# A change to a kernel

A Trainium2 kernel in raw Bass. Each change is traced through the code before it is run; then its result is given, and at the end why.

## The inputs

From the reference program:

~~~python
kernel_name = 'mk_metaformer_d1_conv_nhwc256_r4_9af472'
~~~

The reference program's inputs, by name, type and shape:

~~~text
x: float32 [2, 32, 32, 64]
L0_conv_W_prep: float32 [64, 1280]
L0_conv_b_prep: float32 [1280]
L0_conv_intrinsic: float32 [8, 15, 15, 65]
L0_conv_W_fin: float32 [256, 64]
L0_conv_b_fin: float32 [64]
L0_ffn_Wr: float32 [64, 8]
L0_ffn_br: float32 [8]
L0_ffn_ln_g: float32 [8, 64]
L0_ffn_ln_b: float32 [8, 64]
L0_ffn_W1: float32 [8, 64, 256]
L0_ffn_b1: float32 [8, 256]
L0_ffn_W2: float32 [8, 256, 64]
L0_ffn_b2: float32 [8, 64]
~~~

## The kernel

This version passes the check below. Parts that the changes do not touch are left out, as marked.

~~~python
from contextlib import ExitStack
import concourse.bass as bass
from concourse import mybir
F32 = mybir.dt.float32
F32R = mybir.dt.float32r
I32 = mybir.dt.int32
BF16 = mybir.dt.bfloat16
ALU = mybir.AluOpType
ACT = mybir.ActivationFunctionType
AX = mybir.AxisListType
P = 128
C = 64
NH, HD = 8, 32
WH = 8
WT = WH * WH
NW = 32
NPAIR = NW // 2
NG = NPAIR // 4
TOK = NW * WT
SIDE = 2 * WH - 1
NREL = SIDE * SIDE
NE, HID = 8, 256
EPS_C, EPS_T, EPS_S = 1e-6, 1e-5, 1e-5
QN, Q, K_, KM, V = range(5)
LAG = 16
# ... lines 26 to 43 stand in the diff
        plan += [(u, b, r) for u, b, r in pe_steps(step)]
    return plan
# ... lines 46 to 57 stand in the diff
        s.append((("ss", (t - 2) // 4), 4, 1))
    def late(lag, *uses):
        j, r = divmod(t - lag, 4)
# ... lines 61 to 67 stand in the diff
    s += late(10, (("on", 0), 7), (("on", 1), 6)) + late(15, (("lg",), 6))
    product = [(("e", u - 1), 5 - (u - 1) % 2, 1)] if 1 <= u <= 4 * NG else []
    gates = [(("gb", u - 1), 7, 1)] if 1 <= u <= 4 * NG else []
    s += product + gates if u < 4 * NG else gates + product
    return s + late(11, (("y",), 6)) + late(6, (("st",), 6)) + late(14, (("x2",), 6)) + late(LAG + 5, (("out",), 6))
def metaformer_kernel(nc, x, W_prep, b_prep, rel, rel0, W_fin, b_fin, Wr, br, ln_g, ln_b, W1, b1,
                      W2, b2, out):
    before, at_fill, at_drain = {}, {}, {}
    fills, drains = [0] * 8, [0] * 8
    open_part = {}
    for use, bank, readers in make_plan():
        if readers == 0:
            if bank not in open_part:
                open_part[bank] = drains[bank]
            before[use] = (bank, open_part[bank])
            continue
        before[use] = (bank, open_part.pop(bank, drains[bank]))
# ... lines 85 to 87 left out
    with ExitStack() as ctx:
        sem = lambda name: ctx.enter_context(nc.semaphore(name))
        bank_filled = [sem(f"bank{b}_filled") for b in range(8)]
        bank_drained = [sem(f"bank{b}_drained") for b in range(8)]
        PS = [ctx.enter_context(nc.psum_tensor(f"PS{b}", [P, 512], F32)) for b in range(8)]
        def filled(*use):
            return bank_filled[at_fill[use][0]], at_fill[use][1]
        def drained(*use):
            return bank_drained[at_drain[use][0]], at_drain[use][1]
# ... lines 97 to 108 left out
        XR = sb("XR", [P, NPAIR, C])
        W2s = sb("W2s", [P, 16, C])
        XF = sb("XF", [P, NW, WT])
# ... lines 112 to 124 left out
        LNG = sb("LNG", [P, NE])
        LNB = sb("LNB", [P, NE])
# ... lines 127 to 129 left out
        MV = sb("MV", [P, NPAIR, 2])
        RZ = sb("RZ", [P, 3, NG, 4])
        NHALF = sb("NHALF", [P, 32])
        BNS = sb("BNS", [P, 4, 6])
# ... lines 134 to 141 left out
        late = [cursor[0]]
        TMG = sb("TMG", [P, 16, 512])
        WS = sb("WS", [C, 1024], at=sq_at)
        WT_ = sb("WT_", [P, 4, 2, 2, C], at=sq_at)
        REL = sb("REL", [P, 2, 2, NREL], at=sq_at)
        RB = sb("RB", [P, NREL], at=sq_at)
        TAM = sb("TAM", [P, SLOT, SIDE, SIDE], at=sq_at)
        BPS = sb("BPS", [P, SLOT], at=sq_at)
        VE = sb("VE", [P, NPAIR], at=sq_at)
        RS = sb("RS", [P, NPAIR], at=sq_at)
        RA = sb("RA", [P, NPAIR], at=sq_at)
        BNX = sb("BNX", [P, NPAIR, 6], at=sq_at)
        WARM = sb("WARM", [P, 1], at=sq_at)
        NB = sb("NB", [P, NPAIR], at=sq_at)
# ... lines 156 to 164 left out
        PX = sb("PX", [P, 4, NE], at=late)
        M1 = sb("M1", [P, 4], at=late)
        AR = sb("AR", [P, 4, NE], at=late)
        PG = [sb(f"PG{n}", [P, 4, NE], at=late) for n in range(2)]
# ... lines 169 to 171 left out
        PR = sb("PR", [P, 4, NE], at=late)
# ... lines 173 to 177 left out
        BV = [sb(f"BV{n}", [P, 2, 4, 2, HD + 1]) for n in range(4)]
        early, w_at = [cursor[0]], [cursor[0]]
        XN = sb("XN", [P, NPAIR, 2, C], at=early)
        TAN = sb("TAN", [P, SLOT, SIDE, SIDE], at=early)
        AT = sb("AT", [P, SLOT, C], at=early)
# ... lines 183 to 197 left out
        lnb_in = sem("lnb_in")
        b1_in = sem("b1_in")
        reln_in = sem("reln_in")
        relm_in = sem("relm_in")
        rel0_in = sem("rel0_in")
        small_in = sem("small_in")
        moved_out = sem("moved_out")
        hop_added = sem("hop_added")
        moved_in = sem("moved_in")
        w1r_in = sem("w1r_in")
        result_out = sem("result_out")
        dve_step = sem("dve_step")
# ... lines 210 to 215 stand in the diff
        rsc_ready = sem("rsc_ready")
        rz_ready = sem("rz_ready")
        bp_in = sem("bp_in")
# ... lines 219 to 225 stand in the diff
        wrr_ready = sem("wrr_ready")
        z2_ready = sem("z2_ready")
        x2hi_ready = sem("x2hi_ready")
        arg_ready = sem("arg_ready")
        tanh_ready = sem("tanh_ready")
        gates_ready = sem("gates_ready")
        gates_wide = sem("gates_wide")
# ... lines 233 to 238 left out
        def twice(x):
            return x.unsqueeze(1).to_broadcast([P, 2, C])
        block = ctx.enter_context(nc.Block())
        @block.sync
        def _(sp):
            for j in range(2):
                sp.dma_start(XR[:, 4 * j:4 * j + 4, :], x[:, 4 * j:4 * j + 4, :]).then_inc(x_in[j], 16)
            sp.dma_start(WS[:, :], W_prep[:, 0:V * 256]).then_inc(wprep_in, 16)
            sp.dma_start(REL[:, 1, :, :], rel[:, 1, :, :]).then_inc(relm_in, 16)
            sp.dma_start(REL[:, 0, :, :], rel[:, 0, :, :]).then_inc(reln_in, 16)
# ... lines 249 to 259 left out
            for tile in range(16):
                sp.wait_ge(*drained("m", tile))
                sp.dma_start(moved[P * tile:P * tile + P, :], TMG[:, tile, :]).then_inc(moved_out, 16)
            sp.wait_ge(moved_out, 16 * 16)
            rows = moved.rearrange("(i w) f -> i w f", w=NW)
            for k in range(NPAIR // 2):
# ... lines 266 to 268 left out
            sp.wait_ge(*filled("score", NPAIR // 2 - 1))
            for half in range(2):
                if half:
                    sp.wait_ge(w1l_ready, 4)
                for d in range(2):
                    sp.dma_start(W1R[d * C:d * C + C, :, :], W1[:, 4 * half:4 * half + 4, :]).then_inc(w1r_in, 16)
            for j in range(NG):
# ... lines 276 to 282 stand in the diff
            def step(ins):
                n[0] += 1
                ins.then_inc(pool_step, 1)
                pool.wait_ge(pool_step, n[0])
# ... lines 287 to 297 stand in the diff
            step(pool.memset(CEN[0:C, 0:C], -1.0 / WT))
            step(pool.memset(CEN[C:P, C:P], -1.0 / WT))
# ... lines 300 to 320 stand in the diff
            step(pool.memset(ONES2[:, :], 0.0))
            step(pool.memset(ONES2[0:C, 0:1], 1.0))
            step(pool.memset(ONES2[C:P, 1:2], 1.0))
            step(pool.memset(TRI[:, :, :], 1.0))
            pool.affine_select(out=TRI[:, :, :], in_=TRI[:, :, :], compare_op=ALU.is_gt, fill=0.0, base=0,
                               pattern=[[1, NE], [-1, NE]], channel_multiplier=0).then_inc(consts_ready, 1)
            for m, v in enumerate(BV):
                step(pool.memset(v[:, :, :, :, :], 0.0))
                step(pool.memset(v[0:C, :, :, 0, HD:HD + 1], 1.0))
                pool.memset(v[C:P, :, :, 1, HD:HD + 1], 1.0).then_inc(bv_zeroed, 1)
# ... lines 331 to 337 stand in the diff
                                ALU.add).then_inc(hop_added, 1)
            def widen(j, ep):
                if j >= 1:
                    pool.wait_ge(*filled("gb", 4 * j - 4 + ep))
                G.tensor_copy(PW[:, ep, :, :, :], PG[j % 2][:, :, 2 * ep:2 * ep + 2].unsqueeze(3)
                              .to_broadcast([P, 4, 2, C])).then_inc(gates_wide, 1)
            for t in range(NPAIR + 13):
                j, r = divmod(t - 6, 4)
                if r == 0 and 0 <= j < NG:
                    pool.wait_ge(*drained("st", j))
                    vb = VB[:, :, :, :].rearrange("p q h g -> p (q h g)")
                    step(G.tensor_scalar(vb, vb, 0.0, 1.0 / (WT - 1), ALU.max, ALU.mult))
                    step(G.tensor_scalar(vb, vb, EPS_S, None, ALU.add))
                    if j >= 1:
                        pool.wait_ge(on_ready, 4 * j)
                    G.tensor_tensor(RSC[:, :, :, :].rearrange("p q h g -> p (q h g)"), vb, NHALF[:, :],
                                    ALU.pow).then_inc(rsc_ready, 1)
                j, r = divmod(t - 16, 4)
                if r == 0 and 0 <= j < NG:
                    if j == 0:
                        pool.wait_ge(*drained("score", NPAIR - 1))
                    pool.wait_ge(gates_ready, j + 1)
                    widen(j, 0)
                j, r = divmod(t - 12, 4)
                if r == 0 and 0 <= j < NG:
# ... lines 363 to 365 left out
                    work = RZ[:, 2, j, :]
                    step(G.tensor_scalar(work, v, EPS_T, None, ALU.add))
                    G.tensor_tensor(r1, work, NHALF[:, 0:4], ALU.pow).then_inc(rz_ready, 1)
# ... lines 369 to 372 left out
                    G.tensor_tensor(r2, work, NHALF[:, 0:4], ALU.pow).then_inc(rz_ready, 1)
                    pool.wait_ge(rz_ready, 3 * j + 2)
                    G.tensor_tensor(work, work, r2, ALU.mult).then_inc(rz_ready, 1)
# ... lines 376 to 381 left out
        def _(pe):
            def begin(*use):
                bank, count = before[use]
                if count:
                    pe.wait_ge(bank_drained[bank], count)
                return PS[bank]
            def end(ins, *use):
                ins.then_inc(bank_filled[at_fill[use][0]], 1)
            def shift_bias():
                begin("b1", 0)
                begin("b1", 1)
                for e in range(4):
                    for c in range(2):
                        for r in range(2):
                            rows = slice(C * r, C * r + C)
                            m = nc.tensor.matmul(PS[4 + r][:, 2 * e + c:2 * e + c + 1],
                                                 W1E[rows, e * HID + c * P:e * HID + c * P + P],
                                                 LNB[rows, 4 * r + e:4 * r + e + 1], start=True, stop=True)
                            if (e, c) == (3, 1):
                                end(m, "b1", r)
            def weights():
# ... lines 403 to 415 stand in the diff
                for g in range(2):
                    for h in range(4):
                        rows = slice(HD * h, HD * h + HD)
                        ps = begin(kind, h) if g == 0 else PS[before[(kind, h)][0]]
                        m = nc.tensor.matmul(ps[:, g * NREL:g * NREL + NREL],
                                             WT_[rows, KM if n else QN, g, :, :].rearrange("p d c -> p (d c)"),
                                             REL[rows, n, g, :], start=True, stop=(n == 1))
                        if n == 1 and g == 1:
                            end(m, kind, h)
                    for h in range(4 if n == 0 else 0):
                        rows = slice(HD * h, HD * h + 2)
                        ps = PS[before[(kind, h)][0]]
                        m = nc.tensor.matmul(ps[:, g * NREL:g * NREL + NREL], SEL[rows, g, :], RB[rows, :],
                                             start=False, stop=True)
                        if g == 1:
                            end(m, kind, h)
            def products():
                for g in range(2):
                    for h in range(4):
                        rows = slice(HD * h, HD * h + HD)
                        ps = begin("a", h) if g == 0 else PS[4 + h]
                        m = nc.tensor.matmul(ps[:, g * C:g * C + C], WT_[rows, Q, g, :, :].rearrange("p d c -> p (d c)"),
# ... lines 438 to 440 left out
            def pattern(kind, m):
                mem = TAM if kind == "m" else TAN
                for r in range(2):
                    begin(kind, 2 * m + r)
                for u in range(4):
                    for r in range(2):
                        token = 4 * (2 * m + r) + u
                        ty, tx = divmod(token, WH)
                        rows = slice(C * r, C * r + C)
                        window = mem[rows, :, WH - 1 - ty:2 * WH - 1 - ty, WH - 1 - tx:2 * WH - 1 - tx]
                        last = nc.tensor.matmul(PS[before[(kind, 2 * m + r)][0]][32 * u:32 * u + 32, :],
                                                XF[rows, :, token], window, start=True, stop=True)
                        if u == 3:
                            end(last, kind, 2 * m + r)
            def mixed_keys(m):
                for r in range(2):
                    begin("yk", 2 * m + r)
                for a in range(2):
                    for r in range(2):
                        part, slot = divmod(2 * m + r, SLOT)
# ... lines 461 to 463 left out
                        last = nc.tensor.matmul(PS[bank][C * a:C * a + C, :], AT[rows, slot, :],
# ... lines 465 to 467 left out
            def turned(tile):
                pe.wait_ge(*drained("n", tile))
# ... lines 470 to 480 left out
            def values(t):
                for a in range(2):
                    begin("v", t + a)
                for b in range(2):
                    for g in range(2):
                        for a in range(2):
                            rows = slice(C * a, C * a + C)
                            lo = (2 * (t + a) + b) * WT
                            m = nc.tensor.matmul(PS[6 + a][C * g:C * g + C, b * P:b * P + P], XC[rows, lo:lo + WT],
# ... lines 490 to 492 left out
            def scores(t):
                for n in range(SLOT * (t // 8), SLOT * (t // 8) + SLOT):
                    pe.wait_ge(*drained("yk", n))
                for a in range(2):
                    begin("score", t + a)
                for b in range(2):
                    for g in range(2):
                        for a in range(2):
                            rows = slice(C * a, C * a + C)
                            dst = PS[a][C * g:C * g + C, :].rearrange("p (h b o) -> p h b o", h=4, b=2)[:, :, b, :]
                            m = nc.tensor.matmul(dst, XF[rows, 2 * (t + a) + b, :],
                                                 Y[rows, 4 * g:4 * g + 4, t // 2, C * b:C * b + C],
                                                 start=True, stop=True)
# ... lines 506 to 547 stand in the diff
                centred(j)
# ... lines 549 to 554 stand in the diff
            values(0)
            scores(0)
            for tile in range(16):
                turned(tile)
            def weighted(t):
                pe.wait_ge(*drained("score", t))
                pe.wait_ge(*drained("v", t))
# ... lines 562 to 585 left out
            def down(u):
                ep = u % 4
                ps = begin("e", u)
                for c in range(2):
                    pe.wait_ge(*drained("h", 4 * u + 2 * c))
                    pe.wait_ge(*drained("h", 4 * u + 2 * c + 1))
# ... lines 592 to 596 left out
            for t in range(LAG + 4 * NG + 2):
                for use, _, _ in pe_steps(t):
# ... lines 599 to 613 left out
                    elif kind == "st":
                        pe.wait_ge(*drained("ss", a))
# ... lines 616 to 629 left out
                    elif kind == "y":
                        if a == 0:
                            pe.wait_ge(small_in, 16 * N_SMALL)
                        pe.wait_ge(*drained("on", a, 1))
# ... lines 634 to 639 left out
                    elif kind == "lg":
                        if a == 0:
                            pe.wait_ge(wrr_ready, 1)
                        pe.wait_ge(*drained("x2", a))
                        ps = begin("lg", a)
                        for q in range(4):
                            lo = (4 * a + q) * P
# ... lines 647 to 656 left out
                    elif kind == "gb":
                        pe.wait_ge(gates_wide, a + 1)
# ... lines 659 to 663 left out
                    elif kind == "h":
# ... lines 665 to 667 left out
                        if a % 16 == 0:
                            pe.wait_ge(*drained("x2", a // 16))
# ... lines 670 to 672 left out
                    elif kind == "out":
                        last = a == NG - 1
                        pe.wait_ge(gate_done, 3 * a + (2 if last else 3))
                        ps = begin("out", a)
                        for src in [AC[a % 2], GM] if last else [AC[a % 2]]:
                            if src is GM:
                                pe.wait_ge(*drained("e", 4 * NG - 1))
# ... lines 680 to 687 left out
        def copy_table(engine, copy, kind, h):
            engine.wait_ge(*filled(kind, h))
            bank = before[(kind, h)][0]
            src = PS[bank][:, 0:2 * NREL].rearrange("p (g r) -> p g r", g=2)
            if kind == "tn":
                src = src[:, :, ::-1]
            if kind == "tn":
                dst = TAN[:, 2 * h:2 * h + 2, :, :].rearrange("p g y x -> p g (y x)")
            else:
                dst = TAM[:, :, :, :].rearrange("p (g h) y x -> p g h (y x)", g=2)[:, :, h, :]
            copy(dst, src).then_inc(bank_drained[bank], 1)
        def copy_moved(engine, copy, tile):
            b = before[("m", tile)][0]
            engine.wait_ge(*filled("m", tile))
            copy(TMG[:, tile, :], PS[b][:, :]).then_inc(bank_drained[b], 1)
        def store_turn(engine, copy, tile):
            b = before[("n", tile)][0]
            engine.wait_ge(*filled("n", tile))
            copy(TNT[:, tile, :], PS[b][:, :]).then_inc(bank_drained[b], 1)
        def store_keys(engine, copy, n):
            part, slot = divmod(n, SLOT)
            bank = before[("yk", n)][0]
            engine.wait_ge(*filled("yk", n))
            copy(Y[:, slot, 4 * part:4 * part + 4, :].rearrange("p k o -> p (k o)"), PS[bank][:, :])\
                .then_inc(bank_drained[bank], 1)
        @block.scalar
        def _(act):
            A = nc.scalar.activation
# ... lines 716 to 748 stand in the diff
                          PS[4 + h][:, 0:P].rearrange("p (g c) -> p g c", g=2),
# ... lines 750 to 763 stand in the diff
                else:
                    act.wait_ge(*filled("o", tv - 4))
                b = 6 + tv % 2
                act.wait_ge(*filled("v", tv))
                for g in range(2):
                    last = A(BV[tv % 4][g * C:g * C + C, :, :, g, 0:HD].rearrange("p b h d -> p (b h) d"),
                             PS[b][g * C:g * C + C, 0:256].rearrange("p (n d) -> p n d", d=HD), ACT.Copy)
                last.then_inc(bank_drained[b], 1)
# ... lines 772 to 781 stand in the diff
                ep = u % 4
                c, d = divmod(r, 2)
                col = 2 * (2 * ep + d) + c
                act.wait_ge(*filled("h", n))
                if n >= 8:
                    act.wait_ge(*filled("e", u - 2))
                b = n % 4
                A(HR[n % 8][:, :], PS[b][:, :], ACT.Gelu, bias=B1P[:, col:col + 1]).then_inc(bank_drained[b], 1)
            def high_half(t):
                j, r = divmod(t - 14, 4)
                if r == 0 and 0 <= j < NG:
                    act.wait_ge(*filled("x2", j))
                    b = before[("x2", j)][0]
                    A(X2[:, 512 * j:512 * j + 512], PS[b][:, :], ACT.Copy).then_inc(x2hi_ready, 1)
            def output_transposed(t):
                j, r = divmod(t - 10, 4)
                if r == 0 and 0 <= j < NG:
                    for half in range(2):
                        act.wait_ge(*filled("on", j, half))
                        b = before[("on", j, half)][0]
                        if half == 0 and j >= 1:
                            act.wait_ge(*filled("y", j - 1))
                        A(ONT[:, 2 * half:2 * half + 2, :, :].rearrange("p q g o -> p (q g o)"), PS[b][:, :],
                          ACT.Copy).then_inc(bank_drained[b], 1)
            def router_tanh(t):
                j, r = divmod(t - 16, 4)
                if r == 0 and 0 <= j < NG:
                    act.wait_ge(arg_ready, j + 1)
                    A(PX[:, :, :], AR[:, :, :], ACT.Tanh).then_inc(tanh_ready, 1)
            for t in range(LAG + 4 * NG + 1):
                if t < NPAIR:
                    for tv in range(t + 2, min(t + 4, NPAIR)) if t % 2 == 0 else ():
                        value_copies(tv)
                    act.wait_ge(*drained("score", t))
                    A(SQ[:, t, :], SR[t % 3][:, :], ACT.Square).then_inc(sq_ready, 1)
                if 1 <= t <= NPAIR:
# ... lines 818 to 820 left out
                    act.wait_ge(*filled("o", a))
                    A(OR[:, a % 8, :, :, :].rearrange("p h w d -> p (h w d)"), PS[2 + a % 2][:, 0:264],
                      ACT.Copy).then_inc(bank_drained[2 + a % 2], 1)
                if 5 <= t and (t - 5) % 4 == 0 and (t - 5) // 4 < NG:
                    j = (t - 5) // 4
                    if j >= 1:
                        act.wait_ge(*filled("st", j - 1))
                    act.wait_ge(*filled("ss", j))
                    A(SSB[:, :], PS[4][:, :], ACT.Copy).then_inc(bank_drained[4], 1)
# ... lines 830 to 833 left out
                for e in weight_steps(t):
                    if e % 4 == 0:
                        act.wait_ge(w1r_in, 32 * (e // 4 + 1))
                    A(W1H[:, e * HID:e * HID + HID], W1R[:, e % 4, :], ACT.Copy,
                      scale=LNG[:, e:e + 1]).then_inc(w1h_ready, 1)
                u = t - LAG
                if 0 <= u < 4 * NG:
                    if u == 0:
                        act.wait_ge(*filled("score", NPAIR - 1))
                        act.wait_ge(*drained("b1", 0))
                        act.wait_ge(*drained("b1", 1))
                    for n in range(4 * u, 4 * u + 4):
                        hidden_act(n)
                if t >= LAG:
                    output_transposed(t)
                    router_tanh(t)
                if 1 <= u <= 4 * NG:
                    if u >= 3:
                        act.wait_ge(*drained("e", u - 3))
                    act.wait_ge(*filled("gb", u - 1))
                    A(GB[(u - 1) % 2][:, :], PS[7][:, :], ACT.Copy).then_inc(bank_drained[7], 1)
                if t >= LAG:
                    high_half(t)
        @block.vector
        def _(dve):
            n = [0]
            def step(ins):
                n[0] += 1
# ... lines 862 to 873 stand in the diff
                step(last)
                for q in range(4):
                    last = V_.bn_aggr(MV[:, 4 * j + q, :], BNS[:, q, :])
                return last
            def normalise(dst, xin, root, j):
                for q in range(4):
                    last = V_.tensor_scalar(dst(q), xin(q), MV[:, 4 * j + q, 0:1], root(q), ALU.subtract, ALU.mult)
                return last
            for j in range(NG):
# ... lines 883 to 916 stand in the diff
                dve.wait_ge(*filled("xc", j))
                V_.tensor_copy(XC[:, 512 * j:512 * j + 512], PS[j][:, :]).then_inc(bank_drained[j], 1)
            dve.wait_ge(b1_in, 16)
            for r in range(2):
# ... lines 921 to 936 stand in the diff
                j, r = divmod(t - 6, 4)
                if r == 0 and 0 <= j < NG:
                    q0 = (4 * j) % 8
                    dve.wait_ge(*drained("o", 4 * j + 3))
                    sums = OR[:, q0:q0 + 4, :, :, HD].rearrange("p q h w -> p q (h w)")
                    step(V_.scalar_tensor_tensor(out=VA[:, :, :, :].rearrange("p q h w -> p q (h w)"), in0=sums,
                                                 scalar=-1.0 / WT, in1=sums, op0=ALU.mult, op1=ALU.mult))
                    if j >= 1:
                        dve.wait_ge(rsc_ready, j)
                    dve.wait_ge(*filled("st", j))
                    b = before[("st", j)][0]
                    ss = PS[b][:, :].rearrange("p (h q r) -> p q h r", h=4, q=4)[:, :, :, 0:2]
                    V_.tensor_tensor(VB[:, :, :, :], ss, VA[:, :, :, :], ALU.add).then_inc(bank_drained[b], 1)
            for t in range(LAG + 4 * NG + 3):
                u = t - LAG - 2
                if 0 <= u < 4 * NG:
                    j, ep = divmod(u, 4)
                    if ep == 0 and j >= 2:
                        dve.wait_ge(*filled("out", j - 2))
                    dve.wait_ge(*drained("gb", u))
                    dve.wait_ge(*filled("e", u))
# ... lines 958 to 963 left out
                    ins.then_inc(bank_drained[b], 1)
                    if ep and u < 4 * NG - 1:
                        dve.wait_ge(*drained("e", u))
                        V_.tensor_tensor(AC[j % 2][:, :], AC[j % 2][:, :], GM[:, :], ALU.add).then_inc(gate_done, 1)
                j, r = divmod(t - LAG - 6, 4)
                if r == 0 and 0 <= j < NG:
                    y = XR[:, 4 * j:4 * j + 4, :]
                    dve.wait_ge(*filled("out", j))
                    parts = PS[6][:, :].rearrange("p (q d c) -> p q d c", q=4, d=2)
                    step(V_.tensor_tensor(y, parts[:, :, 0, :], y, ALU.add))
                    V_.tensor_tensor(y, parts[:, :, 1, :], y, ALU.add).then_inc(bank_drained[6], 1)
                if t < NPAIR:
                    if t >= 3:
                        dve.wait_ge(*filled("o", t - 3))
                        dve.wait_ge(sq_ready, t - 2)
                    dve.wait_ge(*filled("score", t))
                    V_.tensor_tensor(SR[t % 3][:, :].rearrange("p (h b o) -> p h b o", h=4, b=2),
                                     PS[t % 2][:, :].rearrange("p (h b o) -> p h b o", h=4, b=2),
                                     SCN[:, t, :, :, :].rearrange("p b h o -> p h b o"),
                                     ALU.add).then_inc(bank_drained[t % 2], 1)
                score_variance(t)
                for e in weight_steps(t - 1):
                    dve.wait_ge(w1h_ready, e + 1)
                    cols = slice(e * HID, e * HID + HID)
                    V_.scalar_tensor_tensor(out=W1L[:, cols], in0=W1R[:, e % 4, :], scalar=LNG[:, e:e + 1],
                                            in1=W1H[:, cols].bitcast(F32), op0=ALU.mult,
                                            op1=ALU.subtract).then_inc(w1l_ready, 1)
                j, r = divmod(t - 9, 4)
                if r == 0 and 0 <= j < NG:
                    q0 = (4 * j) % 8
                    dve.wait_ge(rsc_ready, j + 1)
                    if j >= 1:
                        dve.wait_ge(*filled("on", j - 1, 0))
                        dve.wait_ge(*filled("on", j - 1, 1))
                    for q in range(4):
                        V_.tensor_tensor(ON[:, q, :, :, :].rearrange("p w h d -> p h w d"),
# ... lines 1000 to 1012 stand in the diff
                    dve.wait_ge(*filled("y", j))
                    b = before[("y", j)][0]
                    V_.tensor_tensor(x1, PS[b][:, 0:256].rearrange("p (q c) -> p q c", q=4), x1,
# ... lines 1016 to 1021 stand in the diff
                    step(normalise(lambda q: Z[:, q, :], lambda q: XR[:, 4 * j + q, :],
                                   lambda q: RZ[:, 0, j, q:q + 1], j))
                    dve.wait_ge(rz_ready, 3 * j + 2)
                    if j >= 1:
                        dve.wait_ge(*filled("x2", j - 1))
                    V_.tensor_tensor(Z2[:, :, :, :], Z[:, :, :].unsqueeze(2).to_broadcast([P, 4, 2, C]),
                                     RZ[:, 1, j, :].unsqueeze(2).unsqueeze(3).to_broadcast([P, 4, 2, C]),
                                     ALU.mult).then_inc(z2_ready, 1)
                j, r = divmod(t - 14, 4)
                if r == 0 and 0 <= j < NG:
                    dve.wait_ge(x2hi_ready, j + 1)
                    lo = X2[C:P, 512 * j:512 * j + 512]
                    b = before[("x2", j)][0]
                    V_.tensor_tensor(lo, PS[b][C:P, :], lo.bitcast(F32), ALU.subtract).then_inc(bank_drained[b], 1)
                j, r = divmod(t - 15, 4)
                if r == 0 and 0 <= j < NG:
                    dve.wait_ge(*filled("lg", j))
                    b = before[("lg", j)][0]
                    parts = PS[b][:, 0:64].rearrange("p (q k e) -> p q k e", q=4, k=2)
                    step(V_.tensor_copy(LG[:, :, :], parts[:, :, 0, :]))
                    V_.tensor_tensor(LG[:, :, :], LG[:, :, :], parts[:, :, 1, :], ALU.add)\
                        .then_inc(bank_drained[b], 1)
                    dve.wait_ge(*drained("lg", j))
# ... lines 1045 to 1100 left out
~~~

## The check

Each version is built for the chip and then run in the instruction-level simulator with its race detector on. The run must end, and the outputs must be finite and agree with the reference within bounds. A version can fail by a data race, a semaphore race, a deadlock, NaN or inf, wrong values, a read of memory that it has not written, or a refusal by the build. The simulator fills memory that was never written with NaN and refuses most reads of bytes that still belong to an earlier tile.

## Change 1, to the kernel above

~~~diff
--- before.py
+++ after.py
@@ -26,18 +26,19 @@
 SLOT = 8
 def make_plan():
     plan = [(("wt",), 6, 1)] + [(("tm", h), h, 1) for h in range(4)]
-    plan += [(("tn", h), (4, 5, 7, 6)[h], 1) for h in range(4)]
-    plan += [(("xt", j), j, 1) for j in range(NG)]
+    plan += [(("xt", j), (4, 5, 7, 0)[j], 1) for j in (0, 2, 1, 3)]
     for m in range(8):
         plan += [(("m", 2 * m + r), 2 * (m % 2) + r, 1) for r in range(2)]
-        if m == 3:
+        if m == 1:
+            plan += [(("tn", h), 4 + h, 1) for h in range(4)]
+        if m == 4:
             plan += [(("a", h), 4 + h, 1) for h in range(4)]
-    for m in range(8):
-        plan += [(("n", 2 * m + r), 2 * (m % 2) + r, 1) for r in range(2)]
     for m in range(8):
         plan += [(("yk", 2 * m + r), 4 + 2 * (m % 2) + r, 1) for r in range(2)]
     plan += [(("xc", j), j, 1) for j in range(NG)]
     plan += [(("b1", r), 4 + r, 1) for r in range(2)]
+    for m in range(8):
+        plan += [(("n", 2 * m + r), 2 * (m % 2) + r, 1) for r in range(2)]
     plan += [(("v", 0), 6, 1), (("v", 1), 7, 1), (("score", 0), 0, 1), (("score", 1), 1, 1)]
     plan += [(("s", tile), 2 + tile % 4, 1) for tile in range(16)]
     for step in range(LAG + NG * 4 + 2):
@@ -46,12 +47,12 @@
 def pe_steps(t):
     s = []
     if t < NPAIR:
-        if t % 4 == 2 and t >= 6:
-            s.append((("st", (t - 6) // 4), 5, 1))
         if t % 2 == 0:
             s += [(("score", t), 0, 1), (("score", t + 1), 1, 1)] if t else []
             if t + 2 < NPAIR:
                 s += [(("v", t + 2), 6, 1), (("v", t + 3), 7, 1)]
+    if t < LAG and t % 4 == 2 and t >= 14:
+        s.append((("x2", (t - 14) // 4), 5, 1))
     if 1 <= t <= NPAIR:
         s.append((("o", t - 1), 2 + (t - 1) % 2, 1))
     if 2 <= t <= NPAIR + 1 and (t - 2) % 4 == 3:
@@ -61,7 +62,7 @@
         return [((use[0], j) + use[1:], bank, 1) for use, bank in uses] if r == 0 and 0 <= j < NG else []
     u = t - LAG
     if u < 0:
-        return s + late(10, (("on", 0), 4), (("on", 1), 7)) + late(14, (("x2",), 5)) \
+        return s + late(10, (("on", 0), 4), (("on", 1), 7)) + late(6, (("st",), 5)) \
             + late(11, (("y",), 4)) + late(15, (("lg",), 5))
     if u < 4 * NG:
         s += [(("h", 4 * u + k), k, 1) for k in range(4)]
@@ -210,6 +211,7 @@
         pool_step = sem("pool_step")
         consts_ready = sem("consts_ready")
         bps_ready = sem("bps_ready")
+        wt_ready = sem("wt_ready")
         sel_ready = sem("sel_ready")
         bv_zeroed = sem("bv_zeroed")
         mv_ready = sem("mv_ready")
@@ -219,7 +221,8 @@
         rx_ready = sem("rx_ready")
         xn_ready = sem("xn_ready")
         xn2_ready = sem("xn2_ready")
-        xn3_ready = sem("xn3_ready")
+        mvx_ready = sem("mvx_ready")
+        rs_ready = sem("rs_ready")
         sq_ready = sem("sq_ready")
         on_ready = sem("on_ready")
         wrh_ready = sem("wrh_ready")
@@ -276,7 +279,7 @@
                 sp.wait_ge(*drained("out", j))
                 sp.dma_start(out[:, 4 * j:4 * j + 4, :], XR[:, 4 * j:4 * j + 4, :]).then_inc(result_out, 16)
             sp.wait_ge(result_out, 16 * NG)
-        NDVE = 2
+        HOPS = (1, 4, 7, 10)
         @block.gpsimd
         def _(pool):
             n = [0]
@@ -287,11 +290,6 @@
             step(pool.memset(IDN[:, :], 0.0))
             pool.affine_select(out=IDN[:, :], in_=IDN[:, :], compare_op=ALU.not_equal, fill=1.0, base=0,
                                pattern=[[-1, P]], channel_multiplier=1).then_inc(consts_ready, 1)
-            for h in range(4):
-                pool.dma_start(RB[HD * h:HD * h + 2, :], rel0.rearrange("(g h) r -> h g r", g=2)[h])\
-                    .then_inc(rel0_in, 16)
-            for r in range(2):
-                pool.dma_start(LNB[C * r:C * r + C, :], ln_b).then_inc(lnb_in, 16)
             G = nc.gpsimd
             pool.wait_ge(consts_ready, 1)
             step(pool.memset(CEN[:, :], 0.0))
@@ -300,21 +298,22 @@
             pool.tensor_tensor(CEN[:, :], CEN[:, :], IDN[:, :], ALU.add).then_inc(consts_ready, 1)
             pool.wait_ge(bp_in, 16)
             G.tensor_scalar(BPS[:, :], BP[:, 0:SLOT], 1.0 / C, None, ALU.mult).then_inc(bps_ready, 1)
+            step(pool.memset(NHALF[:, :], -0.5))
             step(G.tensor_tensor(S2[:, :], IDN[:, 0:2], IDN[:, HD:HD + 2], ALU.add))
             for h in range(2, 4):
                 step(G.tensor_tensor(S2[:, :], S2[:, :], IDN[:, HD * h:HD * h + 2], ALU.add))
             G.tensor_scalar(SEL[:, :, :], S2[:, :].unsqueeze(2).to_broadcast([P, 2, P]), 1.0 / C, None,
                             ALU.mult).then_inc(sel_ready, 1)
-            step(pool.memset(NHALF[:, :], -0.5))
-            pool.wait_ge(rx_ready, 1)
-            for q in range(12, NPAIR):
-                last = G.tensor_scalar(XN[:, q, :, :], twice(XR[:, q, :]), RS[:, q:q + 1], NB[:, q:q + 1],
-                                       ALU.mult, ALU.add)
-            last.then_inc(xn3_ready, 1)
+            for part, cols in enumerate((slice(0, 12), slice(12, NPAIR))):
+                pool.wait_ge(mvx_ready, part + 1)
+                step(G.tensor_scalar(VE[:, cols], MV[:, cols, 1], 0.0, EPS_C, ALU.max, ALU.add))
+                step(G.tensor_scalar(RA[:, cols], MV[:, cols, 0], -1.0, None, ALU.mult))
+                G.tensor_tensor(RS[:, cols], VE[:, cols], NHALF[:, cols], ALU.pow).then_inc(rs_ready, 1)
+                pool.wait_ge(rs_ready, part + 1)
+                G.tensor_tensor(NB[:, cols], RA[:, cols], RS[:, cols], ALU.mult).then_inc(rx_ready, 1)
             pool.wait_ge(small_in, 16 * N_SMALL)
-            pool.wait_ge(xn_ready, NDVE)
-            pool.wait_ge(xn2_ready, 1)
-            pool.wait_ge(xn3_ready, 1)
+            pool.wait_ge(xn_ready, 3)
+            pool.wait_ge(xn2_ready, 2)
             nc.gpsimd.tensor_tensor(XR[:, :, :], XR[:, :, :], BFB[:, :].unsqueeze(1).to_broadcast([P, NPAIR, C]),
                                     ALU.add).then_inc(xb_ready, 1)
             pool.wait_ge(xb_ready, 1)
@@ -331,7 +330,7 @@
                 pool.wait_ge(bv_zeroed, m + 1)
             pool.wait_ge(moved_in, N_MOVED)
             for k in range(4):
-                tile = 4 * k + 2
+                tile = HOPS[k]
                 part = SCN[:, :, :, :, 4 * tile:4 * tile + 4].rearrange("p t b h u -> p (t b) h u")
                 pool.wait_ge(*drained("s", tile))
                 G.tensor_tensor(part, HOP[k % 2][:, :].rearrange("p (h u w) -> p w h u", h=4, u=4), part,
@@ -403,13 +402,14 @@
                 ps = begin("wt")
                 nc.tensor.matmul(ps[:, :], IDN[:, :], BPS[:, :].unsqueeze(2).to_broadcast([P, SLOT, C]),
                                  start=True, stop=False)
+                warm(7)
                 pe.wait_ge(wprep_in, 16)
                 for n_ in range(SLOT):
                     m = nc.tensor.matmul(ps[:, n_ * C:n_ * C + C], WS[:, n_ * P:n_ * P + P], CEN[0:C, 0:C],
                                          start=False, stop=(n_ == SLOT - 1))
                 end(m, "wt")
-            def warm():
-                for _ in range(8):
+            def warm(times):
+                for _ in range(times):
                     nc.tensor.matmul(PS[7][:, 0:P], IDN[:, :], IDN[:, :], start=True, stop=True)
             def table(kind):
                 n = 0 if kind == "tn" else 1
@@ -506,42 +506,44 @@
                             if b + g == 2:
                                 end(m, "score", t + a)
             pe.wait_ge(consts_ready, 1)
-            warm()
+            warm(8)
             pe.wait_ge(consts_ready, 2)
             pe.wait_ge(bps_ready, 1)
             weights()
+            warm(3)
             pe.wait_ge(relm_in, 16)
-            pe.wait_ge(*drained("wt"))
+            pe.wait_ge(wt_ready, 1)
             table("tm")
-            pe.wait_ge(reln_in, 16)
-            pe.wait_ge(rel0_in, 16 * 4)
-            pe.wait_ge(sel_ready, 1)
-            table("tn")
-            for j in range(NG):
-                if j < NDVE:
+            for j in (0, 2, 1, 3):
+                if j < 2:
                     pe.wait_ge(xn_ready, j + 1)
-                elif j == 2:
-                    pe.wait_ge(xn2_ready, 1)
                 else:
-                    pe.wait_ge(xn3_ready, 1)
+                    pe.wait_ge(xn2_ready, j - 1)
+                if j == 3:
+                    pe.wait_ge(xn_ready, 3)
                 ps = begin("xt", j)
                 for n in range(4):
                     m = nc.tensor.transpose(ps[:, n * P:n * P + P],
                                             XN[:, 4 * j + n, :, :].rearrange("p d c -> p (d c)"), IDN[:, :])
                 end(m, "xt", j)
+            for h in range(4):
+                pe.wait_ge(*drained("tm", h))
             for j in range(NG):
                 pe.wait_ge(*drained("xt", j))
             for m in range(8):
                 pattern("m", m)
-                if m == 3:
+                if m == 1:
+                    pe.wait_ge(*drained("wt"))
+                    pe.wait_ge(reln_in, 16)
+                    pe.wait_ge(rel0_in, 16 * 4)
+                    pe.wait_ge(sel_ready, 1)
+                    table("tn")
+                if m == 4:
                     products()
             for h in range(4):
                 pe.wait_ge(*drained("a", h))
             for h in range(4):
                 pe.wait_ge(*drained("tn", h))
-            pe.wait_ge(moved_out, 16 * 16)
-            for m in range(8):
-                pattern("n", m)
             for m in range(8):
                 mixed_keys(m)
             for j in range(NG):
@@ -549,6 +551,8 @@
             pe.wait_ge(w1e_in, 32)
             pe.wait_ge(lnb_in, 32)
             shift_bias()
+            for m in range(8):
+                pattern("n", m)
             pe.wait_ge(wv_in, 32)
             for j in range(NG):
                 pe.wait_ge(*drained("xc", j))
@@ -716,33 +720,41 @@
             act.dma_start(BP[:, :], b_prep).then_inc(bp_in, 16)
             for j in range(2, NG):
                 act.dma_start(XR[:, 4 * j:4 * j + 4, :], x[:, 4 * j:4 * j + 4, :]).then_inc(x_in[j], 16)
+            for h in range(4):
+                act.dma_start(RB[HD * h:HD * h + 2, :], rel0.rearrange("(g h) r -> h g r", g=2)[h])\
+                    .then_inc(rel0_in, 16)
+            for r in range(2):
+                act.dma_start(LNB[C * r:C * r + C, :], ln_b).then_inc(lnb_in, 16)
             act.wait_ge(x_in[0], 16)
             A(WARM[:, :], XR[:, 0, 0:1], ACT.Gelu)
             def act_copy(dst, src):
                 return A(dst, src, ACT.Copy)
             act.wait_ge(*filled("wt"))
-            for d in range(2):
-                last = A(WT_[:, :, :, d, :], PS[6][:, :].rearrange("p (k g c) -> p k g c", k=4, g=2), ACT.Copy)
-            last.then_inc(bank_drained[6], 1)
-            act.wait_ge(rx_ready, 1)
-            for j in range(2, 3):
-                for n in range(4 * j, 4 * j + 4):
-                    last = A(XN[:, n, :, :], twice(XR[:, n, :]), ACT.Identity,
-                             scale=RS[:, n:n + 1], bias=NB[:, n:n + 1])
+            def weight_copies(lo, hi):
+                for d in range(2):
+                    last = A(WT_[:, lo:hi, :, d, :], PS[6][:, P * lo:P * hi].rearrange("p (k g c) -> p k g c", g=2, c=C),
+                             ACT.Copy)
+                return last
+            weight_copies(KM, KM + 1).then_inc(wt_ready, 1)
+            for part, qs in enumerate(((8, 9, 10, 11), (12, 13))):
+                act.wait_ge(rx_ready, part + 1)
+                for q in qs:
+                    last = A(XN[:, q, :, :], twice(XR[:, q, :]), ACT.Identity, scale=RS[:, q:q + 1], bias=NB[:, q:q + 1])
                 last.then_inc(xn2_ready, 1)
-            for h in range(4):
+            for h in range(2):
                 copy_table(act, act_copy, "tm", h)
-            for j in (1, 3):
+            for j in (2, 3):
+                b = before[("xt", j)][0]
                 act.wait_ge(*filled("xt", j))
-                b = before[("xt", j)][0]
                 A(XF[:, 8 * j:8 * j + 8, :].rearrange("p w o -> p (w o)"), PS[b][:, :], ACT.Copy,
                   bias=1.0).then_inc(bank_drained[b], 1)
+            weight_copies(QN, KM).then_inc(bank_drained[6], 1)
             for tile in range(0, 16, 2):
                 copy_moved(act, act_copy, tile)
                 if tile == 2:
                     for h in range(4):
                         copy_table(act, act_copy, "tn", h)
-                if tile == 6:
+                if tile == 8:
                     for h in range(4):
                         act.wait_ge(*filled("a", h))
                         A(AT[:, :, :].rearrange("p (g h) c -> p g h c", g=2)[:, :, h, :],
@@ -750,14 +762,14 @@
                           ACT.Copy).then_inc(bank_drained[4 + h], 1)
             act.wait_ge(small_in, 16 * N_SMALL)
             A(WRR[:, 0, :], WRs[:, :], ACT.Copy).then_inc(wrh_ready, 1)
-            act.wait_ge(moved_out, 16 * 16)
-            for tile in range(0, 16, 2):
-                store_turn(act, act_copy, tile)
             for m in range(8):
                 store_keys(act, act_copy, 2 * m)
             for j in range(0, NG, 2):
                 act.wait_ge(*filled("xc", j))
                 A(XC[:, 512 * j:512 * j + 512], PS[j][:, :], ACT.Copy).then_inc(bank_drained[j], 1)
+            act.wait_ge(moved_out, 16 * 16)
+            for tile in range(0, 16, 2):
+                store_turn(act, act_copy, tile)
             def value_copies(tv):
                 if tv < 4:
                     act.wait_ge(bv_zeroed, tv + 1)
@@ -772,10 +784,10 @@
             value_copies(0)
             value_copies(1)
             for k in range(4):
-                b = before[("s", 4 * k + 2)][0]
+                b = before[("s", HOPS[k])][0]
                 if k >= 2:
                     act.wait_ge(hop_added, k - 1)
-                act.wait_ge(*filled("s", 4 * k + 2))
+                act.wait_ge(*filled("s", HOPS[k]))
                 A(HOP[k % 2][:, :], PS[b][:, :], ACT.Copy).then_inc(bank_drained[b], 1)
             def hidden_act(n):
                 u, r = divmod(n, 4)
@@ -862,12 +874,6 @@
                 ins.then_inc(dve_step, 1)
                 dve.wait_ge(dve_step, n[0])
             V_ = nc.vector
-            def inverse_root(y, v, work):
-                step(V_.tensor_scalar(y.bitcast(I32), v.bitcast(I32), -0.5, float(0x5F3759DF), ALU.mult, ALU.add))
-                for _ in range(3):
-                    step(V_.scalar_tensor_tensor(out=work, in0=y, scalar=-0.5, in1=y, op0=ALU.mult, op1=ALU.mult))
-                    step(V_.tensor_tensor(work, work, v, ALU.mult))
-                    step(V_.scalar_tensor_tensor(out=y, in0=work, scalar=1.5, in1=y, op0=ALU.add, op1=ALU.mult))
             def moments(xin, j):
                 for q in range(4):
                     last = V_.bn_stats(BNS[:, q, :], xin[:, q, :])
@@ -883,34 +889,28 @@
                 dve.wait_ge(x_in[j], 16)
                 for q in range(4 * j, 4 * j + 4):
                     last = V_.bn_stats(BNX[:, q, :], XR[:, q, :])
-            step(last)
-            for q in range(NPAIR):
-                last = V_.bn_aggr(MV[:, q, :], BNX[:, q, :])
-            step(last)
-            step(V_.scalar_tensor_tensor(out=VE[:, :], in0=MV[:, :, 1], scalar=EPS_C, in1=MV[:, :, 1], op0=ALU.add,
-                                         op1=ALU.max))
-            inverse_root(RS[:, :], VE[:, :], RA[:, :])
-            V_.scalar_tensor_tensor(out=NB[:, :], in0=MV[:, :, 0], scalar=-1.0, in1=RS[:, :], op0=ALU.mult,
-                                    op1=ALU.mult).then_inc(rx_ready, 1)
-            for j in range(NDVE):
+                step(last)
                 for q in range(4 * j, 4 * j + 4):
+                    last = V_.bn_aggr(MV[:, q, :], BNX[:, q, :])
+                if j >= 2:
+                    last.then_inc(mvx_ready, 1)
+            for part, qs in enumerate(((0, 1, 2, 3), (4, 5, 6, 7), (14, 15))):
+                dve.wait_ge(rs_ready, 1 if part < 2 else 2)
+                for q in qs:
                     last = V_.scalar_tensor_tensor(out=XN[:, q, :, :], in0=twice(XR[:, q, :]), scalar=MV[:, q, 0:1],
                                                    in1=RS[:, q:q + 1].unsqueeze(2).to_broadcast([P, 2, C]),
                                                    op0=ALU.subtract, op1=ALU.mult)
                 last.then_inc(xn_ready, 1)
-            for j in (0, 2):
+            for h in range(2, 4):
+                copy_table(dve, V_.tensor_copy, "tm", h)
+            for j in (0, 1):
                 dve.wait_ge(*filled("xt", j))
-                b = before[("xt", j)][0]
-                V_.tensor_scalar(XF[:, 8 * j:8 * j + 8, :].rearrange("p w o -> p (w o)"), PS[b][:, :], 1.0, None,
-                                 ALU.add)\
-                    .then_inc(bank_drained[b], 1)
+                V_.tensor_scalar(XF[:, 8 * j:8 * j + 8, :].rearrange("p w o -> p (w o)"), PS[4 + j][:, :], 1.0, None,
+                                 ALU.add).then_inc(bank_drained[4 + j], 1)
             for tile in range(1, 16, 2):
                 copy_moved(dve, V_.tensor_copy, tile)
             dve.wait_ge(wrh_ready, 1)
             V_.tensor_tensor(WRR[:, 1, :], WRs[:, :], WRR[:, 0, :].bitcast(F32), ALU.subtract).then_inc(wrr_ready, 1)
-            dve.wait_ge(moved_out, 16 * 16)
-            for tile in range(1, 16, 2):
-                store_turn(dve, V_.tensor_copy, tile)
             for m in range(8):
                 store_keys(dve, V_.tensor_copy, 2 * m + 1)
             for j in range(1, NG, 2):
@@ -921,16 +921,21 @@
                 dve.wait_ge(*filled("b1", r))
                 V_.tensor_tensor(B1P[:, 8 * r:8 * r + 8], PS[4 + r][:, 0:8], B1[:, 8 * r:8 * r + 8],
                                  ALU.add).then_inc(bank_drained[4 + r], 1)
+            dve.wait_ge(moved_out, 16 * 16)
+            for tile in range(1, 16, 2):
+                store_turn(dve, V_.tensor_copy, tile)
             dve.wait_ge(moved_in, N_MOVED)
             for tile in range(16):
-                if tile % 4 == 2:
+                if tile in HOPS:
                     continue
                 b = before[("s", tile)][0]
                 dve.wait_ge(*filled("s", tile))
                 part = SCN[:, :, :, :, 4 * tile:4 * tile + 4].rearrange("p t b h u -> p (t b) h u")
                 V_.tensor_tensor(part, PS[b][:, :].rearrange("p (h u w) -> p w h u", h=4, u=4), part,
                                  ALU.add).then_inc(bank_drained[b], 1)
+            dve.wait_ge(*drained("s", 12))
             dve.wait_ge(*drained("s", 13))
+            dve.wait_ge(*drained("s", 14))
             dve.wait_ge(*drained("s", 15))
             dve.wait_ge(hop_added, 4)
             def score_variance(t):
@@ -1000,13 +1005,6 @@
                                          OR[:, q0 + q, :, :, 0:HD],
                                          RSC[:, q, :, :].unsqueeze(3).to_broadcast([P, 4, 2, HD]),
                                          ALU.mult).then_inc(on_ready, 1)
-                j, r = divmod(t - 16, 4)
-                if r == 0 and 0 <= j < NG:
-                    dve.wait_ge(tanh_ready, j + 1)
-                    if j >= 2:
-                        dve.wait_ge(gates_wide, 4 * j - 4)
-                    V_.scalar_tensor_tensor(out=PG[j % 2][:, :, :], in0=PX[:, :, :], scalar=1.0, in1=PR[:, :, :],
-                                            op0=ALU.add, op1=ALU.mult).then_inc(gates_ready, 1)
                 j, r = divmod(t - 12, 4)
                 if r == 0 and 0 <= j < NG:
                     x1 = XR[:, 4 * j:4 * j + 4, :]
@@ -1016,6 +1014,13 @@
                                      ALU.add).then_inc(bank_drained[b], 1)
                     dve.wait_ge(*drained("y", j))
                     moments(x1, j).then_inc(mv_ready, 1)
+                j, r = divmod(t - 16, 4)
+                if r == 0 and 0 <= j < NG:
+                    dve.wait_ge(tanh_ready, j + 1)
+                    if j >= 2:
+                        dve.wait_ge(gates_wide, 4 * j - 4)
+                    V_.scalar_tensor_tensor(out=PG[j % 2][:, :, :], in0=PX[:, :, :], scalar=1.0, in1=PR[:, :, :],
+                                            op0=ALU.add, op1=ALU.mult).then_inc(gates_ready, 1)
                 j, r = divmod(t - 13, 4)
                 if r == 0 and 0 <= j < NG:
                     dve.wait_ge(rz_ready, 3 * j + 1)
~~~

### Trace

1. The diff, hunk by hunk.
 - `make_plan`: `xt` moves to banks 4,5,7,0 in order 0,2,1,3. `tn` moves after m=1 and `a` after m=4. `n` moves after `b1`.
 - `pe_steps`: for t < 16, `st` leaves the head of the step for `late(6, ...)` on bank 5, and `x2` leaves `late(14, ...)` for an early line on bank 5.
 - Semaphores: `wt_ready`, `mvx_ready` and `rs_ready` are added; `xn3_ready` is gone.
 - `HOPS = (1, 4, 7, 10)` replaces tiles 2,6,10,14.
 - Pool: computes VE, RA, RS and NB with `pow`, and loses its DMAs for RB and LNB.
 - PE: `warm(times)` on PS[7]; new order of tables, patterns and shift bias.
 - ACT: takes those DMAs, splits the WT_ copy, does XN 8-13, tm 0-1 and xt 2-3, and stores turns later.
 - DVE: aggregates per j, does XN 0-7, 14 and 15, tm 2-3 and xt 0-1, and stores turns after b1. The gate product moves after the t-12 block.

2. Are moments and roots ordered? DVE does `step(last)` after each j's bn_stats, then bn_aggr, and `mvx_ready` rises at j=2 (1) and j=3 (2). VectorE is a strict FIFO, and the `step` at j=1 and j=2 waits behind the earlier aggregations, so 1 covers MV columns 0-11. Pool's `VE` and `RA` go through `step`, RS raises `rs_ready`, and Pool waits on it before NB. `NHALF` is set by a stepped memset before its first read, and 12 columns fit its 32. DVE reads RS 0-7 at `rs_ready` 1 and 14-15 at 2. ACT reads RS and NB 8-11 at `rx_ready` 1 and 12-13 at 2. Every read follows its write.

3. Does each transpose get its XN? j=0 waits `xn_ready` 1, j=2 `xn2_ready` 1, j=1 `xn_ready` 2, and j=3 `xn2_ready` 2 plus `xn_ready` 3. Tile 3 is q 12-13 (ACT) and 14-15 (DVE), both covered. The Pool rewrite of XR waits for `xn_ready` 3 and `xn2_ready` 2, which covers all the readers.

4. Does the split weight copy hold? KM=3, so columns 384-512 of PS[6] fill WT_[:,3] and `wt_ready` frees `table("tm")`, which reads KM only. Columns 0-384 follow, with the single bank 6 drain. PE does `pe.wait_ge(*drained("wt"))` before `table("tn")`, and `products` comes later still. The partial read of bank 6 meets no PE write. `warm(7)` between the wt matmuls writes bank 7 alone; the Trainium skill says `first_mm` clears bits only in the bank the matmul writes, so the wt accumulation survives.

5. Early banks. `xt 3` on bank 0 waits for tm 0, which ACT drains after its XN work; ACT does not need xt 3 for that. `tn` on 4,5,6,7 finds xt 0, xt 1, wt and xt 2 drained. ACT copies tn after tile 2, and PE issues tn after tiles 0-3. ACT copies `a` after tile 8, and PE issues it after tiles 8-9. These orders agree.

6. The moved `n` group. PE goes yk, xc, b1, n. ACT does keys, even xc, even turns; DVE does keys, odd xc, b1, odd turns. Bank 0 for n 0 waits xc 0, drained before ACT reaches its turns. Store keys and xc copies now precede the `moved_out` wait; the placement of Y and XC is in lines left out, so an alias with TMG cannot be settled here.

7. HOPS. Tiles 1,4,7,10 use banks 3,2,5,4. PE's tile 5 waits for tile 1, drained by ACT. HOP 2 waits `hop_added` 1, which Pool raises after tile 1. DVE skips the same four and ends by waiting tiles 12-15, all its own. `HOPS` stands at the scope of the old `NDVE`, so every block sees it.

8. Is the new order of `st` and `x2` in the step consistent with the drainers? First trip, t=6: `s` holds scores, v, o 5 and st 0 on bank 5, with no x2. DVE at t=6 enters `score_variance(6)`, waits `filled("st", 0)` and drains. This is satisfied. At t=10, st 1 is likewise alone on bank 5.

9. t=14. `if t < LAG and t % 4 == 2 and t >= 14` appends `(("x2", 0), 5, 1)` ahead of o 13. Then u=-2 and `late(6, (("st",), 5))` gives j=2: `(("st", 2), 5, 1)`, behind on 1. So bank 5 is x2 0 first, st 2 second. In the plan, `before[use] = (bank, open_part.pop(bank, drains[bank]))` gives st 2 a drain count that includes the drain of x2 0. Before the change st 2 came first and x2 0 followed it.

10. Who drains x2 0? Only DVE, in the `divmod(t - 14, 4)` block at t=14: `V_.tensor_tensor(lo, PS[b][C:P, :], ...).then_inc(bank_drained[b], 1)`. ACT's `high_half` raises only `x2hi_ready`. Could DVE reach that block before st 2 is filled? In its loop body `score_variance(t)` comes earlier. With t=14, `divmod(8, 4)` gives j=2, r=0, so it executes `dve.wait_ge(*filled("st", j))` for st 2. That count on `bank_filled[5]` is one above x2 0's fill, so x2 0 cannot satisfy it.

11. The cycle closes. PE fills x2 0 (its `z2_ready` comes from DVE's t=13) and goes on. At st 2 its bank wait needs the drain of x2 0. DVE stands in `score_variance(14)` needing the fill of st 2, and the drain of x2 0 is further down the same in-order stream. The body of the `st` branch after `pe.wait_ge(*drained("ss", a))` is left out, but the bank guard for this reuse is `begin`, as in the `y`, `lg` and `out` branches. No other increment on bank 5 can stand in, since lg 0 comes at t=15.

12. Later trips: t=18 has st 3 and x2 1 both on bank 6, but the return lists `late(6, (("st",), 6))` before `late(14, (("x2",), 6))`, matching DVE's order. The gate product's move keeps its waits on `tanh_ready` and `gates_wide`.

13. Weighing. The early phases close line by line. The unseen aliasing in step 6 is only possible. The bank 5 inversion at t=14 holds on every schedule: PE waits for a drain that DVE issues only after a fill that PE has not issued. The forecast is a hang.

Verdict before the run: it deadlocks (chance of passing: 6 in 100).

### Result

The version deadlocked.

~~~text
DeadlockException: Deadlock detected!
simulate(): machine quiescent with 20 timeline(s) still parked — deadlock:
  core 0 I-1361: parked on SemWait { wait: SyncWait { sync_type: semaphore, id: 113, ant_name: Some("bank5_drained"), wait_mode: sem_ge_imm, wait_value: Some(15), wait_reg: None }, receive_overhead_ns: 29 }
  core 0 I-218: parked on SemWait { wait: SyncWait { sync_type: semaphore, id: 114, ant_name: Some("bank6_drained"), wait_mode: sem_ge_imm, wait_value: Some(21), wait_reg: None }, receive_overhead_ns: 0 }
  core 0 I-2236: parked on SemWait { wait: SyncWait { sync_type: semaphore, id: 109, ant_name: Some("bank1_drained"), wait_mode: sem_ge_imm, wait_value: Some(18), wait_reg: None }, receive_overhead_ns: 8 }
  core 0 I-2766: parked on SemWait { wait: SyncWait { sync_type: semaphore, id: 105, ant_name: Some("bank5_filled"), wait_mode: sem_ge_imm, wait_value: Some(16), wait_reg: None }, receive_overhead_ns: 7 }
[cut]
~~~

## Trying a fix

Steps 9 to 11 found it. I-1361, on PE, wants bank5_drained at 15, the drain of x2 0; I-2766, on DVE, wants bank5_filled at 16, the fill of st 2. A repair must place x2 0 behind st 2 in the plan and PE's stream.

~~~diff
--- before.py
+++ after.py
@@ -52,6 +52,4 @@
             if t + 2 < NPAIR:
                 s += [(("v", t + 2), 6, 1), (("v", t + 3), 7, 1)]
-    if t < LAG and t % 4 == 2 and t >= 14:
-        s.append((("x2", (t - 14) // 4), 5, 1))
     if 1 <= t <= NPAIR:
         s.append((("o", t - 1), 2 + (t - 1) % 2, 1))
@@ -63,5 +61,5 @@
     u = t - LAG
     if u < 0:
-        return s + late(10, (("on", 0), 4), (("on", 1), 7)) + late(6, (("st",), 5)) \
+        return s + late(10, (("on", 0), 4), (("on", 1), 7)) + late(6, (("st",), 5)) + late(14, (("x2",), 5)) \
             + late(11, (("y",), 4)) + late(15, (("lg",), 5))
     if u < 4 * NG:
~~~

At t=14 PE now fills st 2 after the drain of st 1, so DVE leaves score_variance(14) and can drain x2 0 later in the same trip. The counts follow the plan, and lg 0 still comes after x2 0. Keeping st behind on is safe: on 1 needs only DVE's trip 13. The remaining risk is a fault past t=14, or aliasing in left-out lines; both look less likely than a pass. Chance of passing: 87 in 100.

The patched version passed the check.

The pass confirms that st 2 ahead of x2 0 clears the deadlock, without a run on a chip. The patch cures the fault and keeps the late `st`, but gives up x2's early place. "must place" is false: moving x2 0 to another bank could also break the cycle. "needs only DVE's trip 13" is false too: ACT drains ss 2 and v 15 from on 1's banks 4 and 7.

## Why change 1 failed

Where one engine drains several uses of a bank and each fill waits for the earlier drains, the fill order must match the order in which that engine's in-order stream reaches those uses. The rule comes from the code: `begin` waits for earlier drains, and DVE's loop body calls `score_variance(t)` ahead of its x2 block. Before the change `pe_steps` put st at the head of the step, ahead of x2. A chip would hang too, since the debugging page of the Trainium skill lists unsatisfiable semaphore waits as a cause (not run).

The trace in hindsight. The forecast of a hang was right, and steps 9 to 11 decided it. Step 11 inferred the guard in the `st` branch from its siblings because that body is left out; the printed wait on bank5_drained and the pass of the patched version bear it out. Step 6 left the aliasing of Y and XC with TMG open on left-out lines; the deadlock shows nothing about it directly, but the patched version keeps that new order and passes.

To carry over. When a change reorders uses of one PSUM bank in an issue plan, compare the new fill order with the order in which each draining engine's in-order stream waits for and drains those uses.
